# A change to a kernel

A Trainium2 kernel in Tile for eight cores. Each change is traced through the code before it is run; then its result is given, and at the end why.

## The inputs

From the reference program:

~~~python
kernel_name = 'mk_conv_preact_d1_conv_nchw8_9882b9'
_drawn_inputs = setup_float32
def setup_float32(seed: int = 0):
    np.random.seed(seed)
    _w = jnp.asarray
    def _rec_inputs():
        import jax
        import jax.numpy as jnp
        _gk = jax.random.key(0)
        x = -0.000125 + 0.9999 * jax.random.normal(jax.random.fold_in(_gk, 1), (32, 8, 256, 512), jnp.float32)
        return x
    x = _rec_inputs()
    def _L0_conv_setup():
        import jax, jax.numpy as jnp
        import numpy as np
        T, B, N, D = (32, 8, 256, 512)
        TAU = 2.0
        VTH = 1.0
        ALPHA = 4.0
        def _spike(v):
            s = jax.nn.sigmoid(ALPHA * v)
            return s + jax.lax.stop_gradient((v > 0).astype(v.dtype) - s)
        key = jax.random.key(0)
        k0, k1, k2 = jax.random.split(key, 3)
        scale = 1.0 / np.sqrt(D)
        return {'x': jax.random.normal(k0, (T, B, N, D), jnp.float32), 'tr_mx': jnp.zeros((B, N, D), jnp.float32), 'W_lif': jax.random.normal(k1, (D, D), jnp.float32) * scale, 'b_lif': jnp.zeros((D,), jnp.float32), 'W_rec': jax.random.normal(k2, (D, D), jnp.float32) * scale, 'b_rec': jnp.zeros((D,), jnp.float32)}
    _L0_conv_all = _L0_conv_setup()
    _L0_conv_in = {k: v for k, v in _L0_conv_all.items() if k in ('tr_mx', 'W_lif', 'b_lif', 'W_rec', 'b_rec', )}
    del _L0_conv_all
    return {
        "x": x,
        "L0_conv_tr_mx": _L0_conv_in["tr_mx"],
        "L0_conv_W_lif": _L0_conv_in["W_lif"],
        "L0_conv_b_lif": _L0_conv_in["b_lif"],
        "L0_conv_W_rec": _L0_conv_in["W_rec"],
        "L0_conv_b_rec": _L0_conv_in["b_rec"],
    }
def setup_float32(seed=0):
    import zlib
    import numpy as np
    out = dict(_drawn_inputs(seed))
    spreads = {'L0_conv_tr_mx': (0.0, 0.587), 'L0_conv_b_lif': (0.0, 0.1), 'L0_conv_b_rec': (0.0, 0.1)}
    factors = {}
    for name, (base, spread) in spreads.items():
        noise = np.random.default_rng([zlib.crc32(name.encode()), seed]).standard_normal(out[name].shape)
        drawn = base * np.exp(spread * noise) if base else spread * noise
        out[name] = jnp.asarray(drawn.astype(out[name].dtype))
    for name, factor in factors.items():
        out[name] = (out[name] * factor).astype(out[name].dtype)
    return out
def setup_inputs():
    return {k: jnp.asarray(v).astype(jnp.bfloat16) for k, v in setup_float32(0).items()}
~~~

## The kernel

This version passes the check below.

~~~python
import ml_dtypes
import numpy as np
from concourse import bass, mybir
from concourse.libnrt import (
    PhysicalAddress,
    get_dma_mask_from_physical,
    logical_to_physical_core_id,
)
A = mybir.AluOpType
AF = mybir.ActivationFunctionType
ET = mybir.EngineType
BF = mybir.dt.bfloat16
F32 = mybir.dt.float32
T, B, N, D = 32, 8, 256, 512
NARM = 256
RING = 5
EARLY = 12
CHUNK = 2
BATCHES = [1, 1] + [2] * 15
LOCAL = 6
POW = 2
OUTSTANDING = 2
LEAD = 7
XT = 18
def input_shard_spec():
    return {
        "x": (None, ("core_a", "core_b"), None, None),
        "L0_conv_tr_mx": (("core_a", "core_b", "hbm"), None, None),
    }
def _consts():
    c = np.zeros((128, 40), np.float32)
    c[:, 0:32] = 2.0 ** np.arange(32)[None, :]
    c[:, 32] = 1.0
    c[65, 33] = -1.0
    return c
def _constb():
    c = np.zeros((128, 384), np.float32)
    c[:, 0:128] = np.eye(128)
    c[:, [128 + 64, 128 + 65, 128 + 96]] = -1.0
    c[:, [256 + 0, 256 + 32]] = 1.0
    return c.astype(ml_dtypes.bfloat16)
def _sel():
    s = np.zeros((8, 8, 128), np.float32)
    for r in range(8):
        s[r, 2 * (r // 2) : 2 * (r // 2) + 2, :] = 1.0 / (2 * N * D)
    return s.reshape(64, 128)
def kernel(tc, ins, outs):
    nc = tc.nc
    x, out = ins["x"], outs[0]
    consts = nc.inline_tensor(_consts(), name="gn_consts")
    constb = nc.inline_tensor(_constb(), name="gn_constb")
    seld = nc.inline_tensor(_sel(), name="gn_sel")
    batch_of, starts = {}, []
    t0 = 0
    for j, n in enumerate(BATCHES):
        starts.append(t0)
        for t in range(t0, t0 + n):
            batch_of[t] = j
        t0 += n
    with (
        tc.tile_pool(name="const", bufs=1) as cp,
        tc.tile_pool(name="work", bufs=2) as wp,
        tc.tile_pool(name="pst", bufs=1, space=bass.MemoryType.PSUM) as pst,
        tc.tile_pool(name="ps1", bufs=2, space=bass.MemoryType.PSUM) as ps1,
        tc.tile_pool(name="ps2", bufs=2, space=bass.MemoryType.PSUM) as ps2,
        tc.tile_pool(name="pss", bufs=1, space=bass.MemoryType.PSUM) as pss,
    ):
        ring = [cp.tile([128, 8, 2 * D], BF, name=f"ring{i}") for i in range(RING)]
        recvs = {j: cp.tile([8, 2 * n], F32, name=f"recv{j}") for j, n in enumerate(BATCHES) if starts[j] >= LOCAL}
        xs, xo = {}, {}
        cst = cp.tile([128, 40], F32, name="cst")
        onesn = cp.tile([128, 128], F32, name="onesn")
        half = cp.tile([128, 32], F32, name="half")
        cbf = cp.tile([128, 384], BF, name="cbf")
        sel = cp.tile([8, 128], F32, name="sel")
        wlh = [cp.tile([128, 2, D], BF, name=f"wl{k}") for k in range(2)]
        wl = [wlh[k // 2][:, k % 2, :] for k in range(4)]
        ones1 = cp.tile([128, 1], BF, name="ones1")
        both0 = cp.tile([128, 2, 2 * D], BF, name="both0")
        wr = cp.tile([128, 4, D], BF, name="wr")
        bl = cp.tile([1, D], BF, name="bl")
        br = cp.tile([128, 2, D], BF, name="br")
        lst = cp.tile([128, D], BF, name="lst")
        warm = cp.tile([128, 128], BF, name="warm")
        ident = cbf[:, 0:128]
        mem = cp.tile([128, 2 * D], BF, name="mem", tag="xx", bufs=XT)
        for t in range(T):
            if t < EARLY:
                xs[t] = cp.tile([128, 2 * D], BF, name=f"x{t}", tag="xx", bufs=XT)
            else:
                xs[t] = cp.tile([128, 2 * D], BF, name=f"x{t}")
        chunks = [list(range(t, min(T, t + CHUNK))) for t in range(EARLY, T, CHUNK)]
        def load_x(t):
            src = x[t, bass.ds(own, 1)].rearrange("o (p q) d -> p (o q d)", q=2)
            nc.sync.dma_start(out=xs[t][:], in_=src)
        def load_other(t):
            src = x[t, bass.ds(1 - own, 1)].rearrange("o (p q) d -> p (o q d)", q=2)
            xo[t] = wp.tile([128, 2 * D], BF, name=f"xo{t}", tag="xo", bufs=4)
            nc.sync.dma_start(out=xo[t][:], in_=src)
        with (
            tc.collective(
                replica_groups=[list(range(8))],
                shared_outs=[r[:] for r in ring] + [r[:] for r in recvs.values()] + [xs[t][:] for t in range(EARLY, T)],
                sems=len(recvs) + 2 * RING + 2 + len(chunks),
            ) as cc,
            tc.manual_schedule(),
        ):
            sems = list(cc.sems)
            st_sems = {j: sems.pop() for j in recvs}
            arr_sems = [sems.pop() for _ in range(RING)]
            credits = [sems.pop() for _ in range(RING)]
            fed = [sems.pop() for _ in chunks]
            told = sems.pop()
            arr_half = sems.pop()
            parts = {}
            negm, rstd, rs2, R = {}, {}, {}, {}
            def part(j, o=""):
                if (j, o) not in parts:
                    parts[j, o] = cp.tile([128, 2 * BATCHES[j]], F32, name=f"part{o}{j}")
                return parts[j, o]
            def add_up(t, src, o="", on_dve=False):
                j = batch_of[t]
                i = t - starts[j]
                p = part(j, o)[:, i : i + 1]
                if on_dve:
                    jd = wp.tile([128, 2 * D], BF, name="jd", bufs=1)
                    nc.vector.tensor_scalar(jd[:], src[:], 1.0, 0.0, op0=A.mult, op1=A.add, accum_out=p)
                else:
                    ja = wp.tile([128, 2 * D], BF, name="ja", bufs=1)
                    nc.scalar.activation(ja[:], src[:], AF.Identity, accum_out=p)
            summed = {}
            def sum_both(j):
                n = BATCHES[j]
                sums = pss.tile([128, n], F32, name="sums", tag="st")
                todo = [(i, src[starts[j] + i], c) for i in range(n) for src in (xs, xo) for c in range(8)]
                for k, (i, src, c) in enumerate(todo):
                    nc.tensor.matmul(
                        sums[:, i : i + 1],
                        src[:, c * 128 : (c + 1) * 128],
                        ones1[:],
                        start=(k == 0),
                        stop=(k == len(todo) - 1),
                    )
                summed[j] = sums
            def sum_keep(j):
                nc.vector.tensor_copy(part(j)[:, 0 : BATCHES[j]], summed.pop(j)[:])
            def square_up(t, src, o=""):
                j = batch_of[t]
                n, i = BATCHES[j], t - starts[j]
                ja = wp.tile([128, 2 * D], BF, name="ja", bufs=1)
                nc.scalar.activation(ja[:], src[:], AF.Square, accum_out=part(j, o)[:, n + i : n + i + 1])
            def stats_send(j):
                n = BATCHES[j]
                loc = pss.tile([1, 2 * n], F32, name="loc", tag="st")
                nc.tensor.matmul(loc[:], cst[:, 32:33], part(j)[:], start=True, stop=True)
                mine = cp.tile([1, 2 * n], F32, name=f"mine{j}")
                nc.scalar.copy(mine[:], loc[:])
                inc = cc.remote_dma_broadcast_einops(
                    recvs[j][:], mine[:], remote_sem=st_sems[j], repeat="R p f -> S (R p) f"
                )
                cc.wait_inc(st_sems[j], inc, acquire=[recvs[j][:]])
            def stats_finish(j):
                n, s0 = BATCHES[j], starts[j]
                tot = pss.tile([128, 2 * n], F32, name="tot", tag="st")
                if s0 < LOCAL:
                    nc.tensor.matmul(tot[:], onesn[:], part(j)[:], start=True, stop=False)
                    nc.tensor.matmul(tot[:], onesn[:], part(j, "o")[:], start=False, stop=True)
                else:
                    nc.tensor.matmul(tot[:], sel[:], recvs[j][:], start=True, stop=True)
                ms = cp.tile([128, 2 * n], F32, name=f"ms{j}")
                m, e2 = ms[:, 0:n], ms[:, n : 2 * n]
                nm = cp.tile([128, n], F32, name=f"nm{j}")
                ve = cp.tile([128, n], F32, name=f"ve{j}")
                rd = cp.tile([128, n], F32, name=f"rd{j}")
                r2 = cp.tile([128, n], F32, name=f"r2{j}")
                sd = cp.tile([128, n], F32, name=f"sd{j}")
                rr = cp.tile([128, n], BF, name=f"rr{j}")
                for i in range(n):
                    t = s0 + i
                    negm[t] = nm[:, i : i + 1]
                    rstd[t] = rd[:, i : i + 1]
                    rs2[t] = r2[:, i : i + 1]
                    R[t] = rr[:, i : i + 1]
                nc.vector.tensor_copy(ms[:], tot[:])
                yield
                nc.vector.scalar_tensor_tensor(ve[:], m, -1.0, m, op0=A.mult, op1=A.mult)
                nc.vector.tensor_scalar(nm[:], m, -1.0, None, op0=A.mult)
                yield
                nc.vector.tensor_tensor(ve[:], ve[:], e2, op=A.add)
                nc.vector.tensor_copy(rr[64:128, :], ms[64:128, 0:n])
                yield
                nc.vector.tensor_scalar(ve[:], ve[:], 0.0, 1e-5, op0=A.max, op1=A.add)
                nc.vector.tensor_tensor(rr[96:128, :], ms[96:128, 0:n], rr[96:128, :], op=A.subtract)
                if s0 < POW:
                    nc.gpsimd.tensor_tensor(rd[:], ve[:], half[:, 0:n], op=A.pow)
                    yield
                    nc.vector.tensor_tensor(rr[0:64, :], ve[0:64, :], rd[0:64, :], op=A.mult)
                    nc.vector.tensor_tensor(sd[:], ve[:], rd[:], op=A.mult)
                    nc.vector.tensor_tensor(r2[:], rd[:], cst[:, s0 : s0 + n], op=A.mult)
                else:
                    nc.scalar.activation(sd[:], ve[:], AF.Sqrt)
                    yield
                    nc.vector.tensor_copy(rr[0:64, :], sd[0:64, :])
                    nc.vector.reciprocal(rd[:], sd[:])
                    yield
                    nc.vector.tensor_tensor(r2[:], rd[:], cst[:, s0 : s0 + n], op=A.mult)
                nc.vector.tensor_tensor(rr[32:64, :], sd[32:64, :], rr[32:64, :], op=A.subtract)
            pending = []
            def small(k=1):
                for _ in range(k):
                    while pending:
                        try:
                            next(pending[0])
                            break
                        except StopIteration:
                            pending.pop(0)
            half_a, half_b = range(2), range(2, 4)
            xT, xm, p1, g = {}, {}, {}, {}
            state = {}
            def transposed(block):
                pt = pst.tile([128, 4, 256], BF, name="pt")
                for k in range(4):
                    for q in range(2):
                        a = q * D + k * 128
                        nc.tensor.transpose(pt[:, k, q * 128 : (q + 1) * 128], block(slice(a, a + 128)), ident)
                return pt
            def first(t):
                if t == 0:
                    pt = transposed(lambda c: both0[:, bass.ds(own_pe, 1), c].rearrange("p o f -> p (o f)"))
                else:
                    pt = transposed(lambda c: xs[t][:, c])
                xT[t] = cp.tile([128, 4, 256], BF, name=f"xT{t}", tag="xx", bufs=XT)
                i = t - starts[batch_of[t]]
                total = part(batch_of[t])[:, i : i + 1]
                if t == 0:
                    nc.vector.tensor_copy(xT[t][:], pt[:])
                elif t < LOCAL:
                    nc.scalar.activation(xT[t][:], pt[:], AF.Copy)
                else:
                    nc.scalar.activation(xT[t][:], pt[:], AF.Identity, accum_out=total)
            def center(t):
                xm[t] = wp.tile([128, 4, 256], BF, name="xm")
                if t == 0:
                    nc.gpsimd.tensor_scalar(xm[t][:], xT[t][:], negm[t], None, op0=A.add)
                    return
                nc.scalar.activation(xm[t][:], xT[t][:], AF.Identity, bias=negm[t])
            def shifted(t):
                src = xs[t][:]
                if t == 0:
                    src = both0[:, bass.ds(own_pool, 1), :].rearrange("p o f -> p (o f)")
                nc.gpsimd.tensor_tensor(xs[t][:], src, br[:].rearrange("p q d -> p (q d)"), op=A.add)
            def product_raw(t, part=range(4), ks=range(4)):
                if t not in p1:
                    p1[t] = ps1.tile([128, 4, 256], F32, name="p1")
                for e in part:
                    for k in ks:
                        nc.tensor.matmul(
                            p1[t][:, e, :],
                            wl[k][:, e * 128 : (e + 1) * 128],
                            xT[t][:, k, :],
                            start=(k == 0 and e % 2 == 0),
                            stop=False,
                        )
            def product_bias(t):
                for e in range(4):
                    nc.tensor.matmul(
                        p1[t][:, e, :],
                        lst[:, e * 128 : (e + 1) * 128],
                        R[t].broadcast_to([128, 256]),
                        start=False,
                        stop=(e % 2 == 1),
                    )
            def charge(t):
                Y = wp.tile([128, 4, 256], F32, name="Y", bufs=1)
                nc.vector.scalar_tensor_tensor(Y[:], p1[t][:], rs2[t], state["u"][:], op0=A.mult, op1=A.add)
                state["Y"] = Y
            def gate(t):
                g[t] = wp.tile([128, 4, 256], BF, name="g")
                nc.vector.scalar_tensor_tensor(
                    g[t][:], state["Y"][:], float(2.0 ** (t + 1)), xm[t][:], op0=A.is_le, op1=A.mult
                )
            def reset(t):
                u = wp.tile([128, 4, 256], F32, name="u", bufs=1)
                nc.vector.scalar_tensor_tensor(
                    u[:], state["Y"][:], float(2.0 ** (t + 1)), state["Y"][:], op0=A.is_le, op1=A.mult
                )
                state["u"] = u
            p2s = {}
            def second(t, halves=range(2)):
                for q in halves:
                    p2 = ps2.tile([128, D], F32, name="p2")
                    for k in range(4):
                        nc.tensor.matmul(
                            p2[:], g[t][:, k, q * 128 : (q + 1) * 128], wr[:, k, :], start=(k == 0), stop=(k == 3)
                        )
                    p2s[t, q] = p2
            def final(t, q):
                nc.vector.scalar_tensor_tensor(
                    ring[t % RING][:, 0, q * D : (q + 1) * D],
                    p2s.pop((t, q))[:],
                    rstd[t],
                    xs[t][:, q * D : (q + 1) * D],
                    op0=A.mult,
                    op1=A.add,
                )
            def phys(lg, r, par):
                return PhysicalAddress.from_phys(logical_to_physical_core_id(lg - lg % 8 + r, par, trn_type="TRN2"))
            def engines_for(me, peers):
                masks = {i: get_dma_mask_from_physical(me.phys, peers[i].phys) for i in range(1, 8)}
                engs = {}
                for i in sorted(masks, key=lambda i: bin(masks[i]).count("1")):
                    engs[i] = next(e for e in range(16) if masks[i] >> e & 1 and e not in engs.values())
                return engs
            feeds = {c + 4: c for c in range(len(chunks))}
            def ship(t, half=None):
                s, nxt = t % RING, (t + 1) % RING
                slot = ring[s][:] if half is None else ring[s][:, :, half * D : (half + 1) * D]
                arrived = arr_half if half == 0 else arr_sems[s]
                for arm in tc.SwitchCoreId([ET.Pool], n=NARM):
                    lg, par = arm.logical, arm.node_id_4 & 1
                    r = lg % 8
                    peers = [phys(lg, i, par) for i in range(8)]
                    c = feeds.get(t)
                    if c is not None and r == 1:
                        mask = get_dma_mask_from_physical(arm.pa.phys, peers[0].phys)
                        for i in chunks[c]:
                            cc.remote_dma(
                                xs[i][:],
                                xo[i][:],
                                remote_sem=fed[c],
                                pid=peers[0].pnc,
                                routing_id=peers[0].rid,
                                dma_engine_mask=mask,
                            )
                    if c is not None and r == 0:
                        mask = get_dma_mask_from_physical(peers[1].phys, arm.pa.phys)
                        cc.wait_inc(
                            fed[c], len(chunks[c]) * bin(mask).count("1"), acquire=[xs[i][:] for i in chunks[c]]
                        )
                    if r != 0:
                        mask = get_dma_mask_from_physical(arm.pa.phys, peers[0].phys)
                        if t >= RING:
                            cc.wait_inc(credits[s], 1, block_collective=True)
                        cc.remote_dma(
                            slot[:, r, :],
                            slot[:, 0, :],
                            remote_sem=arrived,
                            pid=peers[0].pnc,
                            routing_id=peers[0].rid,
                            dma_engine_mask=mask,
                        )
                    else:
                        if half == 0:
                            cc.wait_entry_barrier(synchronizes=[ring[s][:]])
                        if RING <= t + 1 < T:
                            engs = engines_for(arm.pa, peers)
                            cc.remote_sem_update(
                                credits[nxt],
                                pid=peers[1].pnc,
                                routing_id=peers[1].rid,
                                dma_engine_mask=1 << engs[1],
                                release=[ring[nxt][:]],
                                local_sem=told,
                            )
                            cc.remote_dma_fused(
                                [
                                    bass.RemoteDMATransfer(
                                        dma_engine_mask=1 << engs[i],
                                        srcs=[],
                                        dsts=[
                                            bass.Dst(None, rid=peers[i].rid, pnc=peers[i].pnc, write_sem=credits[nxt].sem)
                                        ],
                                        alu_op=bass.HOSTGEN_ALU_COPY,
                                    )
                                    for i in range(2, 8)
                                ],
                                local_sem=told,
                            )
                        if t == T - 1:
                            cc.wait_inc(told, 7 * (T - RING), block_collective=True)
                        tot = sum(bin(get_dma_mask_from_physical(p.phys, peers[0].phys)).count("1") for p in peers[1:])
                        cc.wait_inc(arrived, tot, acquire=[slot])
            pieces = []
            def store(t, half=None):
                slot = ring[t % RING][:]
                dst = out[t].rearrange("b (p q) d -> p b (q d)", q=2)
                with tc.If(pid == 0):
                    for i in range(2 if half is None else 1):
                        if half is None:
                            part = (slice(None), slice(4 * i, 4 * i + 4), slice(None))
                        else:
                            part = (slice(None), slice(None), slice(half * D, half * D + D))
                        if len(pieces) >= OUTSTANDING:
                            nc.sync.keepalive_nop([nc.sync.lower_ap(pieces[-OUTSTANDING])])
                        nc.sync.dma_start(out=dst[part], in_=slot[part])
                        pieces.append(dst[part])
            wld = ins["L0_conv_W_lif"][:, :].rearrange("(h k p) e -> h p k e", p=128, k=2)
            nc.scalar.dma_start(out=cbf[:], in_=constb[:, :])
            for i in range(2):
                nc.sync.dma_start(out=both0[:, i, :], in_=x[0, i].rearrange("(p q) d -> p (q d)", q=2))
            nc.scalar.dma_start(out=wlh[0][:], in_=wld[0])
            nc.sync.dma_start(out=wlh[1][:], in_=wld[1])
            nc.scalar.dma_start(out=mem[:], in_=ins["L0_conv_tr_mx"][0].rearrange("(p q) d -> p (q d)", q=2))
            nc.gpsimd.dma_start(out=cst[:], in_=consts[:, :])
            nc.gpsimd.dma_start(out=bl[:], in_=ins["L0_conv_b_lif"][:].rearrange("(o d) -> o d", o=1))
            pid = nc.sync.partition_id()
            own = pid % 2
            own_pe = nc.tensor.partition_id() % 2
            own_pool = nc.gpsimd.partition_id() % 2
            nc.vector.memset(warm[:], 0.0)
            nc.vector.memset(onesn[:], 1.0 / (2 * N * D))
            nc.vector.memset(half[:], -0.5)
            nc.vector.memset(ones1[:], 1.0)
            for j in range(1, len(BATCHES) - len(recvs)):
                nc.vector.memset(part(j, "o")[:, 0 : BATCHES[j]], 0.0)
            wact = cp.tile([128, 8], F32, name="wact")
            nc.vector.memset(wact[:], 0.0)
            nc.scalar.activation(wact[:], wact[:], AF.Sqrt)
            load_x(1)
            load_other(1)
            nc.sync.dma_start(out=wr[:], in_=ins["L0_conv_W_rec"][:, :].rearrange("(k p) e -> p k e", p=128))
            nc.sync.dma_start(
                out=br[:],
                in_=ins["L0_conv_b_rec"][:].rearrange("(o q d) -> o q d", o=1, q=1).broadcast_to([128, 2, D]),
            )
            load_x(2)
            load_other(2)
            load_x(3)
            load_other(3)
            nc.sync.dma_start(out=sel[:], in_=seld[bass.ds(pid * 8, 8), :])
            load_x(4)
            load_other(4)
            for t in range(5, EARLY):
                load_x(t)
            def busy(n):
                wps = ps2.tile([128, D], F32, name="p2")
                for _ in range(n):
                    nc.tensor.matmul(wps[:], warm[:], warm[:, 0:1].broadcast_to([128, D]), start=True, stop=True)
            busy(6)
            add_up(0, both0[:, 0, :], "", True)
            square_up(0, both0[:, 0, :])
            add_up(0, both0[:, 1, :], "o", True)
            first(0)
            square_up(0, both0[:, 1, :], "o")
            rows = ps2.tile([128, D], F32, name="p2")
            for k in range(4):
                nc.tensor.matmul(rows[:], cbf[:, 128:256], wl[k], start=(k == 0), stop=False)
            fin = stats_finish(0)
            for _ in range(4):
                next(fin)
            nc.tensor.matmul(rows[:], cbf[0:1, 256:384], bl[:], start=False, stop=True)
            rowh = wp.tile([128, D], BF, name="rowh", tag="jd", bufs=1)
            nc.scalar.copy(rowh[:], rows[:])
            nc.vector.scalar_tensor_tensor(lst[:], rowh[:], cst[:, 33:34], rows[:], op0=A.mult, op1=A.add)
            for _ in fin:
                pass
            center(0)
            product_raw(0, half_a)
            square_up(1, xs[1])
            memt = transposed(lambda c: mem[:, c])
            u0 = wp.tile([128, 4, 256], F32, name="u", bufs=1)
            nc.scalar.activation(u0[:], memt[:], AF.Copy)
            state["u"] = u0
            product_raw(0, half_b)
            product_bias(0)
            square_up(1, xo[1], "o")
            def paced(t):
                if t < 3 or t - 3 >= len(chunks):
                    return
                c = chunks[t - 3]
                nc.sync.keepalive_nop([nc.sync.lower_ap(xm[t][:])])
                with tc.If(pid != 0):
                    for i in c:
                        load_x(i)
                for i in c:
                    xo[i] = wp.tile([128, 2 * D], BF, name=f"xo{i}", tag="xo", bufs=4)
                with tc.If(pid == 1):
                    for i in c:
                        nc.sync.dma_start(out=xo[i][:], in_=x[i, 0].rearrange("(p q) d -> p (q d)", q=2))
            def ship_out(t, half=None):
                ship(t, half)
                store(t, half)
            def finish(t):
                pending.append(stats_finish(batch_of[t]))
                small()
            def square_own(*ts):
                for t in ts:
                    if t < T:
                        square_up(t, xs[t])
            def square_other(t):
                square_up(t, xo[t], "o")
            def take(*ts):
                for t in ts:
                    if t < T:
                        first(t)
            def tell(t):
                if t < T and t >= LOCAL and (t == T - 1 or batch_of[t + 1] != batch_of[t]):
                    stats_send(batch_of[t])
            charge(0)
            first(1)
            sum_both(1)
            sum_keep(1)
            gate(0)
            finish(1)
            shifted(0)
            product_raw(1, half_a)
            second(0, [0])
            small(3)
            square_up(2, xs[2])
            square_up(2, xo[2], "o")
            reset(0)
            center(1)
            small(9)
            final(0, 0)
            ship_out(0, 0)
            product_raw(1, half_b)
            product_bias(1)
            square_own(3)
            take(2)
            sum_both(2)
            sum_keep(2)
            second(0, [1])
            shifted(1)
            square_other(3)
            charge(1)
            gate(1)
            final(0, 1)
            ship_out(0, 1)
            take(3)
            product_raw(2, half_a)
            finish(2)
            small(3)
            product_raw(2, half_b)
            second(1, [0])
            shifted(2)
            square_own(4)
            center(2)
            reset(1)
            small(9)
            product_bias(2)
            second(1, [1])
            take(4)
            final(1, 0)
            square_other(4)
            load_other(5)
            charge(2)
            final(1, 1)
            ship_out(1)
            product_raw(3)
            product_bias(3)
            sum_both(3)
            shifted(3)
            square_own(5)
            gate(2)
            second(2)
            take(5)
            square_other(5)
            sum_keep(3)
            reset(2)
            center(3)
            final(2, 0)
            finish(4)
            shifted(4)
            take(6)
            square_own(6)
            charge(3)
            small(1)
            final(2, 1)
            ship_out(2)
            paced(3)
            product_raw(4)
            take(7)
            gate(3)
            small(2)
            square_own(7)
            center(4)
            second(3, [0])
            tell(7)
            reset(3)
            small(9)
            product_bias(4)
            second(3, [1])
            final(3, 0)
            shifted(5)
            take(8)
            square_own(8)
            charge(4)
            final(3, 1)
            ship_out(3)
            paced(4)
            product_raw(5)
            product_bias(5)
            take(9)
            square_own(9)
            gate(4)
            second(4)
            tell(9)
            center(5)
            reset(4)
            final(4, 0)
            shifted(6)
            take(10)
            square_own(10)
            charge(5)
            final(4, 1)
            ship_out(4)
            paced(5)
            finish(6)
            product_raw(6)
            take(11)
            small(2)
            gate(5)
            small()
            second(5)
            center(6)
            square_own(11)
            reset(5)
            take(12)
            square_own(12)
            tell(11)
            small(9)
            product_bias(6)
            final(5, 0)
            shifted(7)
            for t in range(6, T):
                if t + 2 < T and starts[batch_of[t + 2]] == t + 2:
                    pending.append(stats_finish(batch_of[t + 2]))
                    steps = (1, 1, 2)
                else:
                    steps = (1, 9, 0)
                charge(t)
                small(steps[0])
                final(t - 1, 1)
                small(steps[1])
                ship_out(t - 1)
                paced(t)
                if t + 1 < T:
                    product_raw(t + 1)
                    product_bias(t + 1)
                if t + 2 < T:
                    shifted(t + 2)
                take(t + LEAD)
                square_own(t + LEAD)
                gate(t)
                second(t)
                if t + 1 < T:
                    center(t + 1)
                tell(t + LEAD)
                small(steps[2])
                reset(t)
                final(t, 0)
            final(T - 1, 1)
            ship_out(T - 1)
~~~

## The check

Each version is built for the chip and then run in the instruction-level simulator with its race detector on. The run must end, and the outputs must be finite and agree with the reference within bounds. A version can fail by a data race, a semaphore race, a deadlock, NaN or inf, wrong values, a read of memory that it has not written, or a refusal by the build. The simulator fills memory that was never written with NaN and refuses most reads of bytes that still belong to an earlier tile. Tile gives a tile its slot at its first write; tiles of one tag take their slots in the order in which the code first writes them, while other ready work may be reordered; a deadlock over slots is found when the kernel is built.

## Change 1, to the kernel above

~~~diff
--- before.py
+++ after.py
@@ -17,11 +17,11 @@
 EARLY = 12
 CHUNK = 2
 BATCHES = [1, 1] + [2] * 15
-LOCAL = 6
+LOCAL = 8
 POW = 2
 OUTSTANDING = 2
-LEAD = 7
-XT = 18
+LEAD = 4
+XT = 16
 def input_shard_spec():
     return {
         "x": (None, ("core_a", "core_b"), None, None),
@@ -39,17 +39,17 @@
     c[:, [128 + 64, 128 + 65, 128 + 96]] = -1.0
     c[:, [256 + 0, 256 + 32]] = 1.0
     return c.astype(ml_dtypes.bfloat16)
-def _sel():
-    s = np.zeros((8, 8, 128), np.float32)
-    for r in range(8):
-        s[r, 2 * (r // 2) : 2 * (r // 2) + 2, :] = 1.0 / (2 * N * D)
-    return s.reshape(64, 128)
+def _pick():
+    s = np.zeros((8, 128, 2, 128), np.float32)
+    s[1:, :, 0] = 1.0 / (2 * N * D)
+    s[0, :, 1] = 1.0 / (2 * N * D)
+    return s.reshape(1024, 256)
 def kernel(tc, ins, outs):
     nc = tc.nc
     x, out = ins["x"], outs[0]
     consts = nc.inline_tensor(_consts(), name="gn_consts")
     constb = nc.inline_tensor(_constb(), name="gn_constb")
-    seld = nc.inline_tensor(_sel(), name="gn_sel")
+    pickd = nc.inline_tensor(_pick(), name="gn_pick")
     batch_of, starts = {}, []
     t0 = 0
     for j, n in enumerate(BATCHES):
@@ -66,20 +66,20 @@
         tc.tile_pool(name="pss", bufs=1, space=bass.MemoryType.PSUM) as pss,
     ):
         ring = [cp.tile([128, 8, 2 * D], BF, name=f"ring{i}") for i in range(RING)]
-        recvs = {j: cp.tile([8, 2 * n], F32, name=f"recv{j}") for j, n in enumerate(BATCHES) if starts[j] >= LOCAL}
+        msgs = {j: cp.tile([128, 2 * n], F32, name=f"msg{j}") for j, n in enumerate(BATCHES) if starts[j] >= LOCAL}
         xs, xo = {}, {}
         cst = cp.tile([128, 40], F32, name="cst")
         onesn = cp.tile([128, 128], F32, name="onesn")
         half = cp.tile([128, 32], F32, name="half")
         cbf = cp.tile([128, 384], BF, name="cbf")
-        sel = cp.tile([8, 128], F32, name="sel")
+        pick = cp.tile([128, 256], F32, name="pick")
         wlh = [cp.tile([128, 2, D], BF, name=f"wl{k}") for k in range(2)]
         wl = [wlh[k // 2][:, k % 2, :] for k in range(4)]
         ones1 = cp.tile([128, 1], BF, name="ones1")
         both0 = cp.tile([128, 2, 2 * D], BF, name="both0")
         wr = cp.tile([128, 4, D], BF, name="wr")
         bl = cp.tile([1, D], BF, name="bl")
-        br = cp.tile([128, 2, D], BF, name="br")
+        br = cp.tile([128, 1, D], BF, name="br")
         lst = cp.tile([128, D], BF, name="lst")
         warm = cp.tile([128, 128], BF, name="warm")
         ident = cbf[:, 0:128]
@@ -93,20 +93,21 @@
         def load_x(t):
             src = x[t, bass.ds(own, 1)].rearrange("o (p q) d -> p (o q d)", q=2)
             nc.sync.dma_start(out=xs[t][:], in_=src)
+        xo_ring = [cp.tile([128, 2 * D], BF, name=f"xo{i}") for i in range(6)]
         def load_other(t):
             src = x[t, bass.ds(1 - own, 1)].rearrange("o (p q) d -> p (o q d)", q=2)
-            xo[t] = wp.tile([128, 2 * D], BF, name=f"xo{t}", tag="xo", bufs=4)
+            xo[t] = xo_ring[t % 6]
             nc.sync.dma_start(out=xo[t][:], in_=src)
         with (
             tc.collective(
                 replica_groups=[list(range(8))],
-                shared_outs=[r[:] for r in ring] + [r[:] for r in recvs.values()] + [xs[t][:] for t in range(EARLY, T)],
-                sems=len(recvs) + 2 * RING + 2 + len(chunks),
+                shared_outs=[r[:] for r in ring] + [r[:] for r in msgs.values()] + [xs[t][:] for t in range(EARLY, T)],
+                sems=len(msgs) + 2 * RING + 2 + len(chunks),
             ) as cc,
             tc.manual_schedule(),
         ):
             sems = list(cc.sems)
-            st_sems = {j: sems.pop() for j in recvs}
+            st_sems = {j: sems.pop() for j in msgs}
             arr_sems = [sems.pop() for _ in range(RING)]
             credits = [sems.pop() for _ in range(RING)]
             fed = [sems.pop() for _ in chunks]
@@ -128,11 +129,12 @@
                 else:
                     ja = wp.tile([128, 2 * D], BF, name="ja", bufs=1)
                     nc.scalar.activation(ja[:], src[:], AF.Identity, accum_out=p)
-            summed = {}
-            def sum_both(j):
+            summed, comb = {}, {}
+            def sum_up(j):
                 n = BATCHES[j]
                 sums = pss.tile([128, n], F32, name="sums", tag="st")
-                todo = [(i, src[starts[j] + i], c) for i in range(n) for src in (xs, xo) for c in range(8)]
+                srcs = (xs, xo) if starts[j] < EARLY else (xo,)
+                todo = [(i, src[starts[j] + i], c) for i in range(n) for src in srcs for c in range(8)]
                 for k, (i, src, c) in enumerate(todo):
                     nc.tensor.matmul(
                         sums[:, i : i + 1],
@@ -142,31 +144,30 @@
                         stop=(k == len(todo) - 1),
                     )
                 summed[j] = sums
-            def sum_keep(j):
-                nc.vector.tensor_copy(part(j)[:, 0 : BATCHES[j]], summed.pop(j)[:])
+            def combine(j):
+                n = BATCHES[j]
+                comb[j] = cp.tile([128, 2 * n], F32, name=f"comb{j}")
+                if starts[j] < EARLY:
+                    nc.vector.tensor_copy(comb[j][:, 0:n], summed.pop(j)[:])
+                else:
+                    nc.vector.tensor_tensor(comb[j][:, 0:n], summed.pop(j)[:], part(j)[:, 0:n], op=A.add)
+                nc.vector.tensor_tensor(comb[j][:, n : 2 * n], part(j)[:, n : 2 * n], part(j, "o")[:, n : 2 * n], op=A.add)
             def square_up(t, src, o=""):
                 j = batch_of[t]
                 n, i = BATCHES[j], t - starts[j]
                 ja = wp.tile([128, 2 * D], BF, name="ja", bufs=1)
                 nc.scalar.activation(ja[:], src[:], AF.Square, accum_out=part(j, o)[:, n + i : n + i + 1])
-            def stats_send(j):
-                n = BATCHES[j]
-                loc = pss.tile([1, 2 * n], F32, name="loc", tag="st")
-                nc.tensor.matmul(loc[:], cst[:, 32:33], part(j)[:], start=True, stop=True)
-                mine = cp.tile([1, 2 * n], F32, name=f"mine{j}")
-                nc.scalar.copy(mine[:], loc[:])
-                inc = cc.remote_dma_broadcast_einops(
-                    recvs[j][:], mine[:], remote_sem=st_sems[j], repeat="R p f -> S (R p) f"
-                )
-                cc.wait_inc(st_sems[j], inc, acquire=[recvs[j][:]])
             def stats_finish(j):
                 n, s0 = BATCHES[j], starts[j]
                 tot = pss.tile([128, 2 * n], F32, name="tot", tag="st")
-                if s0 < LOCAL:
+                if s0 == 0:
                     nc.tensor.matmul(tot[:], onesn[:], part(j)[:], start=True, stop=False)
                     nc.tensor.matmul(tot[:], onesn[:], part(j, "o")[:], start=False, stop=True)
+                elif s0 < LOCAL:
+                    nc.tensor.matmul(tot[:], onesn[:], comb[j][:], start=True, stop=True)
                 else:
-                    nc.tensor.matmul(tot[:], sel[:], recvs[j][:], start=True, stop=True)
+                    nc.tensor.matmul(tot[:], pick[:, 0:128], comb[j][:], start=True, stop=False)
+                    nc.tensor.matmul(tot[:], pick[:, 128:256], msgs[j][:], start=False, stop=True)
                 ms = cp.tile([128, 2 * n], F32, name=f"ms{j}")
                 m, e2 = ms[:, 0:n], ms[:, n : 2 * n]
                 nm = cp.tile([128, n], F32, name=f"nm{j}")
@@ -234,7 +235,7 @@
                 total = part(batch_of[t])[:, i : i + 1]
                 if t == 0:
                     nc.vector.tensor_copy(xT[t][:], pt[:])
-                elif t < LOCAL:
+                elif t < EARLY:
                     nc.scalar.activation(xT[t][:], pt[:], AF.Copy)
                 else:
                     nc.scalar.activation(xT[t][:], pt[:], AF.Identity, accum_out=total)
@@ -245,10 +246,11 @@
                     return
                 nc.scalar.activation(xm[t][:], xT[t][:], AF.Identity, bias=negm[t])
             def shifted(t):
-                src = xs[t][:]
+                dst = xs[t][:].rearrange("p (q d) -> p q d", q=2)
+                src = dst
                 if t == 0:
-                    src = both0[:, bass.ds(own_pool, 1), :].rearrange("p o f -> p (o f)")
-                nc.gpsimd.tensor_tensor(xs[t][:], src, br[:].rearrange("p q d -> p (q d)"), op=A.add)
+                    src = both0[:, bass.ds(own_pool, 1), :].rearrange("p o (q d) -> p (o q) d", q=2)
+                nc.gpsimd.tensor_tensor(dst, src, br[:].broadcast_to([128, 2, D]), op=A.add)
             def product_raw(t, part=range(4), ks=range(4)):
                 if t not in p1:
                     p1[t] = ps1.tile([128, 4, 256], F32, name="p1")
@@ -311,7 +313,8 @@
                 for i in sorted(masks, key=lambda i: bin(masks[i]).count("1")):
                     engs[i] = next(e for e in range(16) if masks[i] >> e & 1 and e not in engs.values())
                 return engs
-            feeds = {c + 4: c for c in range(len(chunks))}
+            feeds = {2 * c + 6: c for c in range(len(chunks))}
+            news = {starts[j] - 3: j for j in msgs}
             def ship(t, half=None):
                 s, nxt = t % RING, (t + 1) % RING
                 slot = ring[s][:] if half is None else ring[s][:, :, half * D : (half + 1) * D]
@@ -321,6 +324,20 @@
                     r = lg % 8
                     peers = [phys(lg, i, par) for i in range(8)]
                     c = feeds.get(t)
+                    j = news.get(t)
+                    if j is not None and r == 1:
+                        mask = get_dma_mask_from_physical(arm.pa.phys, peers[0].phys)
+                        cc.remote_dma(
+                            msgs[j][:],
+                            comb[j][:],
+                            remote_sem=st_sems[j],
+                            pid=peers[0].pnc,
+                            routing_id=peers[0].rid,
+                            dma_engine_mask=mask,
+                        )
+                    if j is not None and r == 0:
+                        mask = get_dma_mask_from_physical(peers[1].phys, arm.pa.phys)
+                        cc.wait_inc(st_sems[j], bin(mask).count("1"), acquire=[msgs[j][:]])
                     if c is not None and r == 1:
                         mask = get_dma_mask_from_physical(arm.pa.phys, peers[0].phys)
                         for i in chunks[c]:
@@ -411,8 +428,8 @@
             nc.vector.memset(onesn[:], 1.0 / (2 * N * D))
             nc.vector.memset(half[:], -0.5)
             nc.vector.memset(ones1[:], 1.0)
-            for j in range(1, len(BATCHES) - len(recvs)):
-                nc.vector.memset(part(j, "o")[:, 0 : BATCHES[j]], 0.0)
+            for j in msgs:
+                nc.vector.memset(msgs[j][:], 0.0)
             wact = cp.tile([128, 8], F32, name="wact")
             nc.vector.memset(wact[:], 0.0)
             nc.scalar.activation(wact[:], wact[:], AF.Sqrt)
@@ -421,16 +438,17 @@
             nc.sync.dma_start(out=wr[:], in_=ins["L0_conv_W_rec"][:, :].rearrange("(k p) e -> p k e", p=128))
             nc.sync.dma_start(
                 out=br[:],
-                in_=ins["L0_conv_b_rec"][:].rearrange("(o q d) -> o q d", o=1, q=1).broadcast_to([128, 2, D]),
+                in_=ins["L0_conv_b_rec"][:].rearrange("(o q d) -> o q d", o=1, q=1).broadcast_to([128, 1, D]),
             )
             load_x(2)
             load_other(2)
             load_x(3)
             load_other(3)
-            nc.sync.dma_start(out=sel[:], in_=seld[bass.ds(pid * 8, 8), :])
-            load_x(4)
-            load_other(4)
-            for t in range(5, EARLY):
+            nc.sync.dma_start(out=pick[:], in_=pickd[bass.ds(pid * 128, 128), :])
+            for t in range(4, 7):
+                load_x(t)
+                load_other(t)
+            for t in range(7, EARLY):
                 load_x(t)
             def busy(n):
                 wps = ps2.tile([128, D], F32, name="p2")
@@ -464,19 +482,20 @@
             product_raw(0, half_b)
             product_bias(0)
             square_up(1, xo[1], "o")
+            def load_rest(*ts):
+                for t in ts:
+                    with tc.If(pid != 0):
+                        load_other(t)
             def paced(t):
-                if t < 3 or t - 3 >= len(chunks):
+                if t < 5 or t % 2 == 0 or (t - 5) // 2 >= len(chunks):
                     return
-                c = chunks[t - 3]
+                c = chunks[(t - 5) // 2]
                 nc.sync.keepalive_nop([nc.sync.lower_ap(xm[t][:])])
                 with tc.If(pid != 0):
                     for i in c:
                         load_x(i)
-                for i in c:
-                    xo[i] = wp.tile([128, 2 * D], BF, name=f"xo{i}", tag="xo", bufs=4)
-                with tc.If(pid == 1):
                     for i in c:
-                        nc.sync.dma_start(out=xo[i][:], in_=x[i, 0].rearrange("(p q) d -> p (q d)", q=2))
+                        load_other(i)
             def ship_out(t, half=None):
                 ship(t, half)
                 store(t, half)
@@ -493,13 +512,10 @@
                 for t in ts:
                     if t < T:
                         first(t)
-            def tell(t):
-                if t < T and t >= LOCAL and (t == T - 1 or batch_of[t + 1] != batch_of[t]):
-                    stats_send(batch_of[t])
+            first(1)
+            sum_up(1)
             charge(0)
-            first(1)
-            sum_both(1)
-            sum_keep(1)
+            combine(1)
             gate(0)
             finish(1)
             shifted(0)
@@ -517,121 +533,152 @@
             product_bias(1)
             square_own(3)
             take(2)
-            sum_both(2)
-            sum_keep(2)
             second(0, [1])
+            sum_up(2)
             shifted(1)
             square_other(3)
             charge(1)
             gate(1)
+            combine(2)
+            finish(2)
             final(0, 1)
             ship_out(0, 1)
             take(3)
-            product_raw(2, half_a)
-            finish(2)
+            product_raw(2)
             small(3)
-            product_raw(2, half_b)
-            second(1, [0])
+            second(1)
             shifted(2)
             square_own(4)
             center(2)
             reset(1)
             small(9)
             product_bias(2)
-            second(1, [1])
             take(4)
             final(1, 0)
             square_other(4)
-            load_other(5)
+            load_other(7)
             charge(2)
             final(1, 1)
             ship_out(1)
+            load_rest(8)
             product_raw(3)
             product_bias(3)
-            sum_both(3)
             shifted(3)
             square_own(5)
+            square_other(5)
             gate(2)
             second(2)
+            sum_up(3)
+            center(3)
+            reset(2)
+            final(2, 0)
+            combine(3)
             take(5)
-            square_other(5)
-            sum_keep(3)
-            reset(2)
-            center(3)
-            final(2, 0)
+            shifted(4)
+            charge(3)
             finish(4)
-            shifted(4)
-            take(6)
-            square_own(6)
-            charge(3)
-            small(1)
             final(2, 1)
             ship_out(2)
-            paced(3)
+            load_rest(9)
+            small()
+            gate(3)
             product_raw(4)
-            take(7)
-            gate(3)
             small(2)
-            square_own(7)
+            square_own(6)
             center(4)
-            second(3, [0])
-            tell(7)
+            second(3)
             reset(3)
             small(9)
             product_bias(4)
-            second(3, [1])
+            square_other(6)
+            take(6)
             final(3, 0)
             shifted(5)
-            take(8)
-            square_own(8)
             charge(4)
             final(3, 1)
             ship_out(3)
-            paced(4)
+            load_rest(10)
             product_raw(5)
             product_bias(5)
-            take(9)
-            square_own(9)
+            square_own(7)
+            square_other(7)
             gate(4)
             second(4)
-            tell(9)
+            sum_up(4)
             center(5)
+            take(7)
             reset(4)
             final(4, 0)
+            combine(4)
             shifted(6)
-            take(10)
-            square_own(10)
+            square_own(8)
             charge(5)
+            finish(6)
             final(4, 1)
             ship_out(4)
+            load_rest(11)
             paced(5)
-            finish(6)
+            small()
+            gate(5)
             product_raw(6)
-            take(11)
             small(2)
-            gate(5)
-            small()
+            center(6)
+            square_other(8)
+            square_own(9)
             second(5)
-            center(6)
-            square_own(11)
             reset(5)
-            take(12)
-            square_own(12)
-            tell(11)
             small(9)
             product_bias(6)
+            square_other(9)
+            take(8)
+            sum_up(5)
             final(5, 0)
+            combine(5)
             shifted(7)
-            for t in range(6, T):
-                if t + 2 < T and starts[batch_of[t + 2]] == t + 2:
-                    pending.append(stats_finish(batch_of[t + 2]))
-                    steps = (1, 1, 2)
-                else:
-                    steps = (1, 9, 0)
+            charge(6)
+            final(5, 1)
+            ship_out(5)
+            product_raw(7)
+            product_bias(7)
+            take(9)
+            square_own(10)
+            gate(6)
+            second(6)
+            center(7)
+            square_other(10)
+            reset(6)
+            final(6, 0)
+            finish(8)
+            small(9 - 6)
+            shifted(8)
+            take(10)
+            charge(7)
+            small()
+            final(6, 1)
+            small(9)
+            ship_out(6)
+            paced(7)
+            product_raw(8)
+            product_bias(8)
+            take(11)
+            square_own(11)
+            gate(7)
+            second(7)
+            center(8)
+            square_other(11)
+            sum_up(6)
+            reset(7)
+            final(7, 0)
+            combine(6)
+            shifted(9)
+            for t in range(8, T):
+                fresh = t + 2 < T and starts[batch_of[t + 2]] == t + 2
                 charge(t)
-                small(steps[0])
+                if not fresh:
+                    small()
                 final(t - 1, 1)
-                small(steps[1])
+                if not fresh:
+                    small(9)
                 ship_out(t - 1)
                 paced(t)
                 if t + 1 < T:
@@ -645,9 +692,15 @@
                 second(t)
                 if t + 1 < T:
                     center(t + 1)
-                tell(t + LEAD)
-                small(steps[2])
+                if t + LEAD < T:
+                    square_other(t + LEAD)
                 reset(t)
                 final(t, 0)
+                if fresh:
+                    finish(t + 2)
+                    small(3)
+                elif t + LEAD < T:
+                    sum_up(batch_of[t + LEAD])
+                    combine(batch_of[t + LEAD])
             final(T - 1, 1)
             ship_out(T - 1)
~~~

### Trace

1. The diff, hunk by hunk.
 - Constants: `LOCAL` 6→8, `LEAD` 7→4, `XT` 18→16 (tag "xx").
 - `_sel` becomes `_pick`, [1024, 256] in DRAM. Tile `sel` becomes `pick` [128, 256] F32, and `recvs` become `msgs` [128, 2n] F32.
 - `br` shrinks to [128, 1, D]. `xo` becomes six fixed tiles `xo_ring`.
 - `shared_outs` and `sems` now follow `msgs`.
 - `sum_both`/`sum_keep` become `sum_up`/`combine`, with new tiles `comb`. `stats_send` and `tell` go, and `stats_finish` has three sources.
 - `first` switches its accumulation at `EARLY`. `shifted` uses 3-D operands.
 - `feeds` is {2c+6: c}. `news` adds a remote DMA of `comb[j]` into core 0's `msgs[j]`.
 - The part memsets are replaced by memsets of `msgs`. `load_rest` is new, `paced` moves to odd t, and prologue and loop are reordered.

2. Batches. `BATCHES` gives starts 0, 1, 2, 4, 6, 8, ..., 30 for j = 0..16. `msgs` exist for j = 5..16 (12 tiles). `news` is {5: 5, 7: 6, ..., 27: 16}. Removing `stats_send` also removes its `wait_inc`, so no orphan wait remains.

3. Space, bytes per partition with 32-byte padding.
 - "xx" falls by 4096, `xo` grows by 4096 (four to six tiles), `br` falls by 1024, and `pick` against `sel` adds 512.
 - Small tiles before: 17·7 stats + 17 part + 4 part-o + 13 recv + 13 mine = 166. After: 119 + 17 + 17 + 16 comb + 12 msgs = 181, which is +480.
 - The net is −32, so the passing layout's total does not grow.

4. Tag "xx". First writes run mem, xs1..xs11, xT0, xT1, xs0, xT2 (16 tiles), then xT3. Do 16 slots suffice?
 - At `take(3)`, mem, xT0, xT1 and xs0 have had their last readers, so 13 tiles are live with xT3.
 - At `take(4)`, xs1..xs11, xT3 and xT4 are live, again 13. Later each xs ends at `final(k, 1)` and the xT lead is four.
 - Under slot-by-slot rotation xT9 would wait for `final(6, 1)` behind a Sqrt. The passing kernel's xT10 would meet the same knot with xs5 and still builds, so slots come from whatever is free. No cycle.

5. Tag "st" has one bank. Does a `tot` fall between a `sums` and its reader? `sum_up(2)`..`combine(2)` holds no `small`; nor do the spans for 3, 4, 5 and 6. In the loop the two calls are adjacent. `tot` is written and copied in the same generator step. Closed.

6. p1, p2, Y and u. `product_raw(7)` follows `charge(5)`. `second(3)` takes both p2 slots after `final(2, 1)`. `reset(t)` precedes `charge(t + 1)` throughout. No slot is asked for before its release.

7. Sums against the in-place `shifted`. `sum_up` reads raw xs only for starts below 12.
 - `sum_up(3)` (t = 4, 5) precedes `shifted(4)`; `sum_up(4)` (6, 7) precedes `shifted(6)`.
 - `sum_up(5)` precedes `shifted(8)`; `sum_up(6)` (10, 11) precedes `shifted(10)` in the loop.
 - From 12 on, `first` accumulates own sums and `combine` adds them. Each `take` and `square_own` also precedes its `shifted`.

8. Written columns. `combine` reads only columns n..2n of part "o", which `square_up` writes. It reads `part(j)[:, 0:n]` only where `first` wrote it. The removed memsets therefore have no remaining reader. Batch 0 still has all four parts from `add_up` and `square_up`.

9. `xo_ring` indices. `load_other` for 1..7 fills slots 1, 2, 3, 4, 5, 0, 1 on every core.
 - `load_rest(8..11)` uses slots 2..5 and skips core 0, which rereads finite old data there.
 - `paced(5)` writes 12, 13 into slots 0, 1 after the readers of 6, 7. `paced(11)` writes 18, 19 there after `sum_up(7)` at t = 9 and `ship(6)`.
 - The last is `paced(23)`: 30, 31, fed at `ship(24)`, taken from t = 26. Closed.

10. Values. Core 0's `pick` has zero weight on `comb` and 1/(2·N·D) on `msgs`; the others have the reverse. Zero times finite data is zero. Core 1's comb covers x[t, 0] and x[t, 1], the pair core 0 needs. On cores 1..7 `msgs` would be NaN without the memset, so the memset serves them.

11. Operands. `combine` reads one PSUM tensor, inside the limit the Trainium skill gives for VectorE. `shifted` runs on Pool with SBUF operands only; a [128, 1, D] tile broadcast to [128, 2, D] is a zero step on a free dimension. At t = 0, (o q) has o = 1 and q stride 512. Legal.

12. Statistics order. `finish(10)` at t = 8 follows `combine(6)` and `ship_out(7)`. `small(3)` reaches the Sqrt step, and t = 9 finishes before `product_bias(10)`. `center(4)` follows the step that writes `nm`, as does `center(6)`.

13. Waits across cores. At `ship(5)` core 1 sends `msgs[5]` before its wait on `credits[0]`; core 0 then takes `bin(mask).count("1")` increments on a semaphore used once. At `ship(6)` the feed likewise precedes the credit wait. No cycle, and no semaphore shared between two messages.

14. Who writes `msgs[5]` on core 0? Locally there is `nc.vector.memset(msgs[j][:], 0.0)`, outside any `If`, so core 0 runs it too. Remotely core 1 writes the same 128 × 16 bytes at `ship(5)`. What orders core 0's memset before core 1's DMA?
 - Core 0's `acquire=[msgs[j][:]]` orders later reads on core 0, not the remote sender.
 - Core 1's first wait on core 0's progress is `cc.wait_inc(credits[s], 1, ...)` for t ≥ 5. In `ship(5)` that line stands after the message. Ships 0..4 carry no credit wait.
 - The entry barrier remains. The memset stands inside `tc.collective`, and the one explicit barrier line names `ring[s][:]`, not `msgs`. Whether core 0's ready signal follows the memset is open.

15. Do the later messages share this? `msgs[6]` leaves at `ship(7)`, after core 1 met the credit core 0 released for ring 0. That release follows the store of `final(0, ·)`, which follows the memsets on VectorE and reads their queue's later results. Those are ordered; only j = 5 is exposed. In the old code no core wrote `recvs` locally, and core 0 never loads `xs[12..]`, so neither had this pair of writers.

16. Weighing. Space, slots, values, waits and written bytes close. The one open pair is core 0's memset of `msgs[5]` against core 1's remote write, with no printed edge between cores. It is possible rather than certain, since an entry signal that waits for the memset would order it. The forecast is a data race, with a pass nearly as likely.

Verdict before the run: it fails with a data race (chance of passing: 46 in 100).

### Result

The version failed with a data race.

~~~text
concourse.bass_interp.WorkerRaceCondition: Worker process crashed during simulation: 1 (exit code 1)
Worker 1 raised bass_rust.RaceCondition: Multi-core race on msg5_117: prior op issued by core 0, current op issued by core 1 (detected on core 0)
WRITE(msg5_117) without proper synchronization with prior op WRITE(msg5_117) which is core 0 DVE instruction #5, but this WRITE is only synchronized with core 0 DVE instructions through #0.
Prior Instruction I-205 : DVE Memset wait:S[DMAHOSTGEN0_88]>=16 out=[dt.float32@msg5_117_set:[[4, 128], [1, 4]]] mode=Const constant=0  layer=timed_kernel
Current Instruction I-2661 :  PL RemoteDMAHostgenTriggerAnt wait:S[monotonic_255]>=R[Pool_monotonic_255_cnt] out=[dt.float32@msg5_117_set:[[4, 128], [1, 4]]] in=[dt.float32@comb5_2641_set:[[4, 128], [1, 4]]] local_sem_update=SyncUpdate(sync_type='semaphore', id=159, ant_name='DMAHOSTGEN3_88', update_mode='sem-add-imm', update_value=16, update_reg=None) dma_engine_masks=[65535] alu_ops=[0] n_srcs=[1] n_dsts=[1] dst_core_ids=[4] dst_routing_ids=[0] dst_write_sems=[134] dst_write_sem_names=['collective_33_88'] src_core_ids=[256] src_read_sems=[256] src_read_sem_names=['']  layer=timed_kernel
Prior Instruction Traceback:
File "kernel.py", line 432, in kernel
nc.vector.memset(msgs[j][:], 0.0)
Current Instruction Traceback:
File "kernel.py", line 640, in kernel
ship_out(5)
File "kernel.py", line 500, in ship_out
ship(t, half)
File "kernel.py", line 330, in ship
cc.remote_dma(
~~~

## Trying a fix

Steps 14 and 15 of the trace found this. The prior operation is core 0's memset at line 432, VectorE instruction #5; the current one is core 1's `cc.remote_dma` at line 330, from `ship_out(5)`, synchronized only through #0. The message must follow the credit wait.

~~~diff
--- before.py
+++ after.py
@@ -326,14 +326,4 @@
                     c = feeds.get(t)
                     j = news.get(t)
-                    if j is not None and r == 1:
-                        mask = get_dma_mask_from_physical(arm.pa.phys, peers[0].phys)
-                        cc.remote_dma(
-                            msgs[j][:],
-                            comb[j][:],
-                            remote_sem=st_sems[j],
-                            pid=peers[0].pnc,
-                            routing_id=peers[0].rid,
-                            dma_engine_mask=mask,
-                        )
                     if j is not None and r == 0:
                         mask = get_dma_mask_from_physical(peers[1].phys, arm.pa.phys)
@@ -359,4 +349,13 @@
                         if t >= RING:
                             cc.wait_inc(credits[s], 1, block_collective=True)
+                        if j is not None and r == 1:
+                            cc.remote_dma(
+                                msgs[j][:],
+                                comb[j][:],
+                                remote_sem=st_sems[j],
+                                pid=peers[0].pnc,
+                                routing_id=peers[0].rid,
+                                dma_engine_mask=mask,
+                            )
                         cc.remote_dma(
                             slot[:, r, :],
~~~

The credit for `ring0` follows core 0's stores of that slot, hence `final(0, ...)`, which VectorE runs after every memset. The blocking wait carries that order to the send. Core 0 issues the credit in `ship(4)` and first needs `msgs[5]` at `finish(8)`, so no cycle arises. Counts and space stay. The remaining risk is a later race or a deadlock that this early stop hid, in the new feeds or the `xo_ring` reuse. Chance of passing: 79 in 100.

The patched version passed the check.

The run confirms that core 1's message, sent behind the credit wait, is ordered after core 0's memset in the simulator; the patched version was not run on a chip. The patch cures the fault. "The message must follow the credit wait" is too strong: core 0 could instead leave `msgs` unwritten. All later messages moved too, though step 15 found them ordered, so core 1 gives up sending statistics ahead of each credit wait.

## Why change 1 failed

The rule, taken from the message, is that a remote write needs an order with the receiver's earlier local write of the same bytes. An acquire on the receiver holds that core's own later accesses, not the sender's write that it counts. Before the change no core wrote `recvs` locally, so there was no such pair to order.

On a chip the memset would be expected to run early on core 0, well before core 1 reaches `ship(5)`, so the wrong order is unlikely there. Nothing printed rules it out: the message says that the send is synchronized with core 0's VectorE only through #0, and the memset is #5. If the memset came last, it would replace core 1's sums with zeros.

The trace in hindsight. The forecast was right, and by the true cause. Step 14 decided it, and its reading of the send and the credit wait holds.

Step 14 left open whether the entry signal follows the memset; the message settles that no such order covers the pair. The build went through, which settles the slot doubt of step 4; that step's inference about free slots rested on the earlier build. Step 15's claim that only j = 5 is exposed was not run alone, because the patched version puts every message behind its credit wait. Its account of the credit for ring 0 is the order that the patched version relies on. The trace named no second fault, and none showed.

To carry over. When a change adds a local initialisation of a buffer that another core writes remotely, look for an order, such as a wait on the sender before its first send into that buffer, that covers the receiver's initialisation, or leave the buffer unwritten on the core that receives into it; an acquire on the receiver does not order the sender.
